# A change to a kernel

A Trainium2 kernel in raw Bass. Each change is traced through the code before it is run; then its result is given, and at the end why.

## The inputs

From the reference program:

~~~python
kernel_name = 'mk_hybrid_d1_jaxref_r4_8a3b77'
~~~

The reference program's inputs, by name, type and shape:

~~~text
L0_attn_a_x: float32 [8, 1024, 256]
L0_attn_a_Wq: float32 [256, 256]
L0_attn_a_Wk: float32 [256, 256]
L0_attn_a_Wv: float32 [256, 256]
L0_attn_a_Wo: float32 [256, 256]
L0_attn_b_maa_x: float32 [256]
L0_attn_b_maa_w: float32 [256]
L0_attn_b_maa_k: float32 [256]
L0_attn_b_maa_v: float32 [256]
L0_attn_b_maa_r: float32 [256]
L0_attn_b_maa_g: float32 [256]
L0_attn_b_maa_w1: float32 [256, 160]
L0_attn_b_maa_w2: float32 [5, 32, 256]
L0_attn_b_Wr: float32 [256, 256]
L0_attn_b_Wk: float32 [256, 256]
L0_attn_b_Wv: float32 [256, 256]
L0_attn_b_Wo: float32 [256, 256]
L0_attn_b_gate_w1: float32 [256, 64]
L0_attn_b_gate_w2: float32 [64, 256]
L0_attn_b_time_decay: float32 [256]
L0_attn_b_decay_w1: float32 [256, 64]
L0_attn_b_decay_w2: float32 [64, 256]
L0_attn_b_u: float32 [4, 64]
L0_attn_b_ln_g: float32 [256]
L0_attn_b_ln_b: float32 [256]
L0_ffn_w_gate: int32 [768, 256]
L0_ffn_w_up: int32 [768, 256]
L0_ffn_w_down: int32 [256, 768]
~~~

## The kernel

This version passes the check below. Parts that the changes do not touch are left out, as marked.

~~~python
import concourse.bass as bass
from concourse import mybir
from contextlib import ExitStack
NB, T, D = 8, 1024, 256
NT = T // 128
HALF = 512
NC = D // 128
NH, DH = 16, 16
HG = 4
NG = NH // HG
HID = 768
NM = HID // 128
DMIX, NMIX = 32, 5
DLOW = 64
WH = 64
NEG = -1.0e38
RING = 6
RUNS = [(0, 3), (3, 2), (5, 1)]
AUG = DH * 6
MIX_ORDER = [0, 4, 3, 1, 2]
LEVELS = 7
ROTATE = [16 * (i // 16) + (i + 8) % 16 for i in range(32)]
def score_units():
    return [(j, f) for j in range(NT) for f in (0, 1) if 128 * j < HALF * (f + 1)]
def max_pieces():
    out = []
    for i in range(NT):
        out.append((i, 0, min(HALF, 128 * (i + 1)), i))
        if i >= 4:
            out.append((i, HALF, 128 * (i + 1) - HALF, NT + i - 4))
    return out
UNITS = score_units()
DIAG_UNITS = [len(UNITS) * g + u for g in range(NG) for u, (j, f) in enumerate(UNITS) if 128 * j >= HALF * f]
PIECES = max_pieces()
NPC = len(PIECES) * HG
KV_ORDER = [0, 2, 1, 3]
DOWN_AT = 6
V_AT = (8, 20)
SLOTS = 7
TURNS = 4
def max_item_of(k):
    return k // len(PIECES), PIECES[k % len(PIECES)]
NSC = NG * NPC
LAG = 12
DELAY = NPC + LAG
AUG_AT = 3
NORM_AT = 6
DEN_AT = LAG + 12
def psum_plan():
    p = []
    def add(b, kind, ns, who):
        p.extend(((b, kind, i), who) for i in ns)
# ... lines 53 to 74 left out
        def ahead(kind, ns, who):
            if nxt is not None:
                add(nxt, kind, ns, who)
# ... lines 78 to 125 left out
PLAN = psum_plan()
NTH = {key: n for n, (key, _) in enumerate(PLAN)}
_seen = {"act": 0, "dve": 0}
RANK = []
# ... lines 130 to 132 left out
def build(nc, x_in, w_at, cs, b_vec, b_mat, ffn_w, consts, out):
    f32, bf16, i32, f32r = mybir.dt.float32, mybir.dt.bfloat16, mybir.dt.int32, mybir.dt.float32r
    ALU, ACT, AX = mybir.AluOpType, mybir.ActivationFunctionType, mybir.AxisListType
    S8 = 1.0 / 127.0
    ctx = ExitStack()
    with ctx:
        def sb(name, shape, dt=f32):
            return ctx.enter_context(nc.sbuf_tensor(name, shape, dt))
        sems = []
        def sem(name):
            s = ctx.enter_context(nc.semaphore(name))
            sems.append(s)
            return s
# ... lines 146 to 148 left out
        xn = attn[:, :, :, :].rearrange("p i g t -> p i (g t)")[:, :, 0:D]
        spare = attn[:, :, :, :].rearrange("p i g t -> p i (g t)")[:, :, D:2 * D]
        rope = sb("rope", [128, 2, T])
# ... lines 152 to 162 left out
        lng = sb("lng", [128, 2, D])
# ... lines 164 to 182 left out
        gst = sb("gst", [128, 8, 6])
        gmv = sb("gmv", [128, 2, 8, 2])
        grs = sb("grs", [128, 2, 8])
        ARENA_AT = -(-nc.sbuf_base // 32) * 32
        ARENA = 125 * 256
        arena = sb("arena", [128, ARENA])
        def region(first, n, dt=f32):
            assert first + n <= ARENA
            a = arena[:, first:first + n]
            return a if dt == f32 else a.bitcast(dt)
        def rounded(name, first, shape):
            assert first + shape[1] * shape[2] <= ARENA
            return nc.alloc_sbuf_tensor_at(name, shape, f32r, offset=ARENA_AT + 4 * first)
        def ct(a):
            return a.rearrange("p (c t) -> p c t", c=NC)
        HIGH = 16384
        LAST = ARENA - 2048
# ... lines 200 to 220 left out
        turned_half = [region(15360 + 512 * k, 512).rearrange("p (a n) -> p a n", a=2) for k in (0, 1)]
        xf = region(HIGH, 4096).rearrange("p (b c t) -> p b c t", b=2, c=NC)
        A = region(HIGH, 4096).rearrange("p (c n h t) -> p c n h t", c=NC, n=NT, h=2)
        qd = region(HIGH + 4096, 4096).rearrange("p (c h t) -> p c h t", c=NC, h=2)
        gt = region(HIGH + 8192, 2048).rearrange("p (i n) -> p i n", i=NT)
        vt = region(HIGH + 10240, 2048).rearrange("p (i n) -> p i n", i=NT)
        spl = [region(at, 3072, bf16).rearrange("p (k s t) -> p k s t", k=4, s=3) for at in (HIGH + 8192, 12288)]
        S = region(HIGH + 12288, 1024).rearrange("p (c n j) -> p c n j", c=NC, n=NT)
        assert HIGH + 13312 <= LAST
        zT = xT[:, :, 1:1 + T]
        ta = [spare[:, 2 * k:2 * k + 2, :] for k in range(4)]
        parts = nc.dram_tensor("parts", (2, 2, 3, DH, NH // 2, T), bf16).ap()
        ones_dram = nc.dram_tensor("ones_dram", (3, NH, T), bf16).ap()
        PB = [ctx.enter_context(nc.psum_tensor(f"PB{i}", [128, 512], f32)) for i in range(8)]
# ... lines 235 to 243 left out
        dve_emptied = sem("dve_emptied")
        x_loaded = [sem(f"x_loaded{i}") for i in (0, 1)]
        x0_loaded = [sem(f"x0_loaded{i}") for i in (0, 1)]
        ln_stat = [sem(f"ln_stat{k}") for k in range(4)]
        ln_aggr = [sem(f"ln_aggr{k}") for k in range(4)]
        ln_eps = [sem(f"ln_eps{k}") for k in range(4)]
        ln_rstd = [sem(f"ln_rstd{k}") for k in range(4)]
        ln_out = [sem(f"ln_out{k}") for k in range(4)]
        resid = [sem(f"resid{k}") for k in range(4)]
        roped = sem("roped")
        rot_chain = sem("rot_chain")
        hi_done = sem("hi_done")
        rem_done = sem("rem_done")
        mid_done = sem("mid_done")
        lo_done = sem("lo_done")
        parts_out = [[sem(f"parts_out{m}_{k}") for k in range(4)] for m in (0, 1)]
        ones_loaded = sem("ones_loaded")
        stacked = [sem(f"stacked{m}") for m in (0, 1)]
        aug_chain = sem("aug_chain")
        aug_loaded = [sem(f"aug_loaded{g}") for g in range(NG)]
        masked = sem("masked")
# ... lines 265 to 279 left out
        tot_done = sem("tot_done")
        q_updated = sem("q_updated")
        k_updated = sem("k_updated")
        s_zeroed = sem("s_zeroed")
        s_chain = sem("s_chain")
        gn_stat = sem("gn_stat")
        gn_aggr = sem("gn_aggr")
        gn_eps = sem("gn_eps")
        gn_rstd = sem("gn_rstd")
        gn_lng = sem("gn_lng")
        gn_chain = sem("gn_chain")
        stored = [sem(f"stored{f}") for f in (0, 1)]
        vp_set = sem("vp_set")
        emptied = {"act": act_emptied, "dve": dve_emptied}
        def bank(b, kind, i):
            return PB[NTH[b, kind, i] % RING]
        def wait_filled(eng, b, kind, i):
            eng.wait_ge(filled, NTH[b, kind, i] + 1)
        def wait_emptied(eng, b, kind, i):
            n = NTH[b, kind, i]
            eng.wait_ge(emptied[PLAN[n][1]], RANK[n])
        def wait_bank(eng, b, kind, i):
            n = NTH[b, kind, i] - RING
            if n >= 0:
                eng.wait_ge(emptied[PLAN[n][1]], RANK[n])
        NW = 2 * NC * HID + NM * D
        WF_AT, WR_AT, ONES_AT = 20 * 1024, 10 * 1024, 26 * 1024
        FLAG_AT = WF_AT - 1
# ... lines 308 to 312 left out
        with nc.Block() as block:
            @block.sync
            def _(sp):
                def load(dst, src):
                    sp.dma_start(dst, src).then_inc(s_w, 16)
# ... lines 318 to 355 left out
            NLOAD = 3 + NH + 2 + 4 + 1 + NMIX + 4 + 1 + 2 + 4 + 3
            @block.gpsimd
            def _(pool):
                pool.memset(wo[:, :, :], 0.0).then_inc(s_zero, 1)
                pool.memset(mw2[:, :, :], 0.0).then_inc(s_zero, 1)
                pool.memset(low2[:, :, :], 0.0).then_inc(s_zero, 1)
                pool.memset(half_neg[:, :], -0.5).then_inc(s_zero, 1)
                pool.memset(xT[:, :, 0:1], 0.0).then_inc(s_zero, 1)
                pool.memset(arena[:, 10000:10001], 0.0).then_inc(s_zero, 1)
                pool.memset(augf[:, :], 0.0).then_inc(s_zero, 1)
                pool.wait_ge(s_zero, 7)
                pool.memset(arena[96:99, ONES_AT:ONES_AT + 512].bitcast(bf16), 1.0).then_inc(s_zero, 1)
            @block.vector
            def _(dve):
# ... lines 370 to 374 left out
                dve.wait_ge(s_split, 2)
                dve.tensor_tensor(arena[:, 0:NW], wf, wr[:, 0, :].bitcast(f32), ALU.subtract).then_inc(s_split, 1)
                dve.wait_ge(s_split, 3)
                dve.tensor_scalar(arena[:, 0:NW], arena[:, 0:NW], 0.0, None, ALU.not_equal).then_inc(s_split, 1)
# ... lines 379 to 399 left out
        def unit(e):
            return e // 4, e // 2 % 2, e % 2
        def halves(a):
            return a.rearrange("p (a n) -> p a n", a=2)
        with nc.Block() as block:
            @block.sync
            def _(sp):
                def rows(a, b, f):
                    return a[b, HALF * f:HALF * f + HALF, :].rearrange("(i p) c -> p i c", p=128)
                def x0_in(p):
                    for f in (0, 1):
                        sp.dma_start(x0[:, 4 * f:4 * f + 4, :], rows(x_in, p, f)).then_inc(x0_loaded[f], 16)
                def x_in_again(b):
                    for f in (0, 1):
                        if b:
                            sp.wait_ge(stored[f], 16 * b)
                        sp.dma_start(xres[:, 4 * f:4 * f + 4, :], rows(x_in, b, f)).then_inc(x_loaded[f], 16)
                def parts_store(p, es):
                    for e in es:
                        m, f, q = unit(e)
                        sp.wait_ge(lo_done, 8 * p + e + 1)
                        for s in range(3):
                            sp.dma_start(parts[m, q, s, :, :, HALF * f:HALF * f + HALF].rearrange("d h t -> h d t"),
                                         spl[m][:, e % 4, s, :]).then_inc(parts_out[m][e % 4], 16)
# ... lines 424 to 449 left out
            @block.gpsimd
            def _(pool):
                def ln_scale(k, b, f):
                    v_, r_ = (mv0, rstd0) if k == 0 else (mv, rstd)
                    pool.wait_ge(ln_aggr[k], 8 * b + 4 * f + 4)
                    v = v_[:, 4 * f:4 * f + 4, 1:2].rearrange("p i a -> p (i a)")
                    pool.tensor_scalar(v, v, 1e-5, 1.0, ALU.add, ALU.mult).then_inc(ln_eps[k], 1)
                    pool.wait_ge(ln_eps[k], 2 * b + f + 1)
                    pool.tensor_tensor(r_[:, 4 * f:4 * f + 4], v, half_neg[:, 0:4], ALU.pow).then_inc(ln_rstd[k], 1)
                ln_scale(0, 0, 0)
                ln_scale(0, 0, 1)
                for b in range(NB):
                    ahead = b + 1 < NB
                    if b:
                        wait_filled(pool, b - 1, "dn3", 3)
                    else:
                        for k in range(4):
                            pool.wait_ge(parts_out[0][k], 48)
                    pool.memset(vp[:, :, :, DH:2 * DH], 0.0).then_inc(vp_set, 1)
                    pool.wait_ge(vp_set, 2 * b + 1)
                    pool.memset(vp[:, :, :, DH:DH + 1], 1.0).then_inc(vp_set, 1)
                    pool.wait_ge(vp_set, 2 * b + 2)
                    def over_sums(g):
                        for f in (0, 1):
                            pool.wait_ge(den_chain, 32 * b + 8 * g + 7 + f)
                            pool.wait_ge(pv_copied, 8 * b + 2 * g + f + 1)
                            a = attn[:, 4 * f:4 * f + 4, g, :]
                            pool.tensor_tensor(a, a, sumT[:, f, :].rearrange("p (i t) -> p i t", i=4),
                                               ALU.mult).then_inc(attn_normed, 1)
                    for U in DIAG_UNITS:
                        g, u = U // len(UNITS), U % len(UNITS)
# ... lines 481 to 489 left out
                    def h_low_part(k, s, e):
                        pool.wait_ge(h_high[s], 2 * NM * b + e + 1)
                        pool.tensor_tensor(hl[:, e % SLOTS, :], turn[:, e % TURNS, :], hh[:, e % SLOTS, :].bitcast(f32),
                                           ALU.subtract).then_inc(h_low[s], 1)
                    for e in range(2 * NM):
                        h_low_part(1, 0, e)
# ... lines 496 to 513 left out
                    for l in range(LEVELS):
# ... lines 515 to 517 left out
                        s2 = src.rearrange("p c (n a) -> p c n a", a=2)
                        pool.tensor_tensor(dst, s2[:, :, :, 0], s2[:, :, :, 1], ALU.mult).then_inc(tot_done, 1)
                        src, at_, n = dst, at_ + n, n // 2
                    wait_filled(pool, b, "vb", 3)
                    pool.memset(A, 0.0).then_inc(a_zeroed, 1)
                    pool.memset(S[:, :, 0, :], 0.0).then_inc(s_zeroed, 1)
                    for l in range(LEVELS):
                        m = 1 << l
                        tm = wdec if l == 0 else tot[:, :, 1024 - 1024 // (m // 2):1024 - 1024 // m]
                        for c in range(NC):
                            wait_filled(pool, b, "level", 4 * l + 2 * c + 1)
                            kv = kk[:, c, :].rearrange("p (n a m) -> p n a m", a=2, m=m)[:, :, 0, :]
                            w = tm[:, c, :].rearrange("p (n a) -> p n a", a=2)[:, :, 1:2].broadcast_to([128, 512 // m, m])
                            if l:
                                pool.wait_ge(k_updated, 2 * LEVELS * b + 2 * (l - 1) + c + 1)
                            pool.tensor_tensor(kv, kv, w, ALU.mult).then_inc(k_updated, 1)
                    for n in range(4):
                        pool.wait_ge(gn_aggr, 32 * b + 8 * n + 8)
                        v = gmv[:, n % 2, :, 1:2].rearrange("p i a -> p (i a)")
                        pool.tensor_scalar(v, v, 0.00064, 1.0, ALU.add, ALU.mult).then_inc(gn_eps, 1)
                        pool.wait_ge(gn_eps, 4 * b + n + 1)
                        pool.tensor_tensor(grs[:, n % 2, :], v, half_neg[:, :], ALU.pow).then_inc(gn_rstd, 1)
                        pool.wait_ge(gn_rstd, 4 * b + n + 1)
                        pool.wait_ge(gn_lng, 4 * b + n + 1)
                        z = xn[:, 2 * n:2 * n + 2, :]
                        zh = z.rearrange("p i (h j) -> p i h j", j=WH)
                        r = grs[:, n % 2, :].rearrange("p (i h a) -> p i h a", i=2, a=1).broadcast_to([128, 2, 4, WH])
                        pool.tensor_tensor(zh, zh, r, ALU.mult).then_inc(gn_chain, 1)
                        pool.wait_ge(gn_chain, 12 * b + 3 * n + 1)
                        pool.tensor_tensor(z, z, lng[:, 1:2, :].broadcast_to([128, 2, D]), ALU.add).then_inc(gn_chain, 1)
                        pool.wait_ge(gn_chain, 12 * b + 3 * n + 2)
                        pool.tensor_tensor(z, z, gt[:, 2 * n:2 * n + 2, :], ALU.mult).then_inc(gn_chain, 1)
                    ln_scale(3, b, 0)
                    ln_scale(3, b, 1)
                    for e in range(2 * NM):
                        h_low_part(3, 1, e)
            @block.scalar
            def _(act):
                def x0T_copy(p, f):
                    for n in (2 * f, 2 * f + 1):
                        wait_filled(act, p, "ln0", n)
                        act.activation(x0T[:, n % 2, HALF * f:HALF * f + HALF], bank(p, "ln0", n)[:, :],
                                       ACT.Copy).then_inc(act_emptied, 1)
                def high(p, e):
                    act.wait_ge(roped, 8 * p + e + 1)
                    act.activation(halves(spl[e // 4][:, e % 4, 0, :]), ta[e % 4], ACT.Copy).then_inc(hi_done, 1)
                def mid(p, e):
                    act.wait_ge(rem_done, 8 * p + e + 1)
                    act.activation(halves(spl[e // 4][:, e % 4, 1, :]), ta[e % 4], ACT.Copy).then_inc(mid_done, 1)
                def split_pair(p, e):
                    high(p, e)
                    high(p, e + 1)
                    mid(p, e)
                    mid(p, e + 1)
# ... lines 572 to 587 left out
                    def pv_out(g):
                        act.wait_ge(pv_units, (NG * b + g + 1) * len(UNITS))
                        for f in (0, 1):
                            act.activation(attn[:, 4 * f:4 * f + 4, g, :],
                                           PB[6 + f][:, :].rearrange("p (i t) -> p i t", i=4),
                                           ACT.Copy).then_inc(pv_copied, 1)
# ... lines 594 to 605 left out
                    def xT_copy(ns):
                        for n in ns:
                            f, c = n // 2, n % 2
                            wait_filled(act, b, "ln2", n)
                            act.activation(xT[:, c, 1 + HALF * f:1 + HALF * f + HALF], bank(b, "ln2", n)[:, :],
                                           ACT.Copy).then_inc(act_emptied, 1)
                    def ffn(k, s):
                        def x_parts(ns):
                            for n in ns:
                                f, c = n // 2, n % 2
                                wait_filled(act, b, f"ln{k}", n)
                                act.activation(xh[:, c, HALF * f:HALF * f + HALF], bank(b, f"ln{k}", n)[:, :],
                                               ACT.Copy).then_inc(x_high[s], 1)
                        def h_part(e):
                            wait_emptied(act, b, f"gu{k}", 2 * e + 1)
                            if e >= SLOTS:
                                wait_filled(act, b, f"dn{k}", 1)
                            act.activation(hh[:, e % SLOTS, :], turn[:, e % TURNS, :], ACT.Copy).then_inc(h_high[s], 1)
# ... lines 624 to 639 left out
                    def lora_out(ns):
                        for n in ns:
                            l, f = n % 2, n // 2
                            wait_filled(act, b, "lora", n)
                            act.activation(lora[:, l, HALF * f:HALF * f + HALF], bank(b, "lora", n)[:, :],
                                           ACT.Tanh).then_inc(act_emptied, 1)
# ... lines 646 to 654 left out
                    def hidden_out(kind, r):
                        for f in (0, 1):
                            wait_filled(act, b, kind, f)
                            act.activation(th[r:r + 64, HALF * f:HALF * f + HALF], bank(b, kind, f)[r:r + 64, :],
                                           ACT.Tanh).then_inc(act_emptied, 1)
# ... lines 660 to 716 left out
            def _(dve):
                def ln_tile(k, i, src, st):
                    dve.bn_stats(st[:, i, :], src[:, i, :]).then_inc(ln_stat[k], 1)
                def ln_means(k, b, f, st, v_):
                    dve.wait_ge(ln_stat[k], 8 * b + 4 * f + 4)
                    for i in range(4 * f, 4 * f + 4):
                        dve.bn_aggr(v_[:, i, :], st[:, i, :]).then_inc(ln_aggr[k], 1)
                def ln_norm(k, b, f, src, dst, v_, r_):
                    dve.wait_ge(ln_aggr[k], 8 * b + 4 * f + 4)
                    dve.wait_ge(ln_rstd[k], 2 * b + f + 1)
                    for i in range(4 * f, 4 * f + 4):
                        dve.tensor_scalar(dst[:, i, :], src[:, i, :], v_[:, i, 0:1], r_[:, i:i + 1],
                                          ALU.subtract, ALU.mult).then_inc(ln_out[k], 1)
                def x0_means(p, f):
                    dve.wait_ge(x0_loaded[f], 16 * (p + 1))
                    for i in range(4 * f, 4 * f + 4):
                        ln_tile(0, i, x0, stats0)
                    ln_means(0, p, f, stats0, mv0)
                def x0_norm(p, f):
                    ln_norm(0, p, f, x0, spare, mv0, rstd0)
                def rotary(p, e):
                    f = e // 2 % 2
                    ps = halves(bank(p, "qk", e)[:, :])
                    cos, sin = (halves(rope[:, r, HALF * f:HALF * f + HALF]) for r in (0, 1))
                    main, turned = ta[e % 4], turned_half[e % 2]
                    if e >= 4:
                        dve.wait_ge(lo_done, 8 * p + e - 3)
                    if e >= 2:
                        dve.wait_ge(roped, 8 * p + e - 1)
                    wait_filled(dve, p, "qk", e)
                    dve.stream_shuffle(turned, ps, ROTATE).then_inc(rot_chain, 1)
                    dve.tensor_tensor(main, ps, cos, ALU.mult).then_inc(dve_emptied, 1)
                    dve.wait_ge(rot_chain, 16 * p + 2 * e + 1)
                    dve.tensor_tensor(turned, turned, sin, ALU.mult).then_inc(rot_chain, 1)
                    wait_emptied(dve, p, "qk", e)
                    dve.wait_ge(rot_chain, 16 * p + 2 * e + 2)
                    dve.tensor_tensor(main, main, turned, ALU.add).then_inc(roped, 1)
                def remainder(p, e):
                    dve.wait_ge(hi_done, 8 * p + e + 1)
                    dve.tensor_tensor(ta[e % 4], ta[e % 4], halves(spl[e // 4][:, e % 4, 0, :]),
                                      ALU.subtract).then_inc(rem_done, 1)
                def low(p, e):
                    dve.wait_ge(mid_done, 8 * p + e + 1)
                    dve.tensor_tensor(halves(spl[e // 4][:, e % 4, 2, :]), ta[e % 4], halves(spl[e // 4][:, e % 4, 1, :]),
                                      ALU.subtract).then_inc(lo_done, 1)
                def pair(what, p, e):
                    what(p, e)
                    what(p, e + 1)
# ... lines 765 to 771 left out
                for b in range(NB):
                    ahead = b + 1 < NB
                    def residual(kind, n, s, scale=None):
                        wait_filled(dve, b, kind, n)
                        a = xres[:, 2 * n:2 * n + 2, :].rearrange("p i c -> p (i c)")
                        if scale is None:
                            dve.tensor_tensor(a, bank(b, kind, n)[:, :], a, ALU.add).then_inc(dve_emptied, 1)
                        else:
                            dve.scalar_tensor_tensor(out=a, in0=bank(b, kind, n)[:, :], scalar=scale, in1=a,
                                                     op0=ALU.mult, op1=ALU.add).then_inc(dve_emptied, 1)
                        wait_emptied(dve, b, kind, n)
                        dve.engine_nop().then_inc(resid[s], 1)
# ... lines 784 to 786 left out
                    def ln_half(k, f):
                        ln_means(k, b, f, stats, mv)
                        ln_norm(k, b, f, xres, xn, mv, rstd)
                    def max_piece(g, k):
                        h, (i, s0, n, col) = max_item_of(k)
                        wait_filled(dve, b, "max", g * NPC + k)
                        dve.reduce_max(mxp[:, g % 2, h, col:col + 1], bank(b, "max", g * NPC + k)[:, 0:n],
                                       axis=AX.X).then_inc(dve_emptied, 1)
                    def den(g, step):
                        for f in (0, 1):
# ... lines 797 to 814 left out
                    def aug_out(g):
                        wait_filled(dve, b, "aug", g)
                        if g >= 2:
                            dve.wait_ge(aug_loaded[g - 2], 48 * (b + 1))
                        elif b:
                            dve.wait_ge(aug_loaded[g + 2], 48 * b)
                        dve.tensor_copy(augT[:, g % 2, :], bank(b, "aug", g)[0:96, 0:64].bitcast(bf16)).then_inc(dve_emptied, 1)
                    for g in range(NG):
                        for k in range(NPC):
# ... lines 824 to 832 left out
                        dve.wait_ge(aug_chain, ac + 1)
                        dve.tensor_scalar(aug[:, 0, :, :], mg[:, :, 0:8], -1.0, None, ALU.mult).then_inc(aug_chain, 1)
                        dve.wait_ge(aug_chain, ac + 2)
                        dve.scalar_tensor_tensor(out=af, in0=mg[:, :, 0:8], scalar=-1.0, in1=aug[:, 0, :, :],
                                                 op0=ALU.mult, op1=ALU.subtract).then_inc(aug_chain, 1)
                        dve.wait_ge(aug_chain, ac + 3)
                        dve.tensor_copy(aug[:, 1, :, :], af).then_inc(aug_chain, 1)
                        dve.wait_ge(aug_chain, ac + 4)
                        dve.tensor_tensor(af, af, aug[:, 1, :, :], ALU.subtract).then_inc(aug_chain, 1)
                        dve.wait_ge(aug_chain, ac + 5)
                        dve.tensor_copy(aug[:, 2, :, :], af).then_inc(aug_chain, 1)
# ... lines 844 to 847 left out
                    def x_low(k, s, ns):
                        for n in ns:
                            f, c = n // 2, n % 2
                            cols = slice(HALF * f, HALF * f + HALF)
                            dve.wait_ge(x_high[s], 4 * b + n + 1)
                            dve.tensor_tensor(xl[:, c, cols], bank(b, f"ln{k}", n)[:, :], xh[:, c, cols].bitcast(f32),
                                              ALU.subtract).then_inc(dve_emptied, 1)
                    for n in range(4):
                        if n == 3:
# ... lines 857 to 862 left out
                    def gate(k, s, e):
                        u = turn[:, e % TURNS, :]
                        dve.wait_ge(tanh_done[s], 2 * NM * b + e + 1)
                        dve.scalar_tensor_tensor(out=u, in0=u, scalar=1.0,
                                                 in1=bank(b, f"gu{k}", 2 * e)[:, :], op0=ALU.add,
                                                 op1=ALU.mult).then_inc(dve_emptied, 1)
                        wait_filled(dve, b, f"gu{k}", 2 * e + 1)
                        wait_emptied(dve, b, f"gu{k}", 2 * e)
                        dve.tensor_tensor(u, bank(b, f"gu{k}", 2 * e + 1)[:, :], u, ALU.mult).then_inc(dve_emptied, 1)
                    def down(k, n):
                        residual(f"dn{k}", n, k, 0.5 * S8 * S8 * S8)
# ... lines 874 to 889 left out
                    def differences(n):
                        f, c = n // 2, n % 2
                        cols = slice(HALF * f, HALF * f + HALF)
                        now = xT[:, c, 1 + HALF * f:1 + HALF * f + HALF]
                        wait_emptied(dve, b, "ln2", n)
                        dve.tensor_tensor(xx[:, c, cols], xT[:, c, cols], now, ALU.subtract).then_inc(xx_done, 1)
                        dve.wait_ge(xx_done, 4 * b + n + 1)
                        dve.scalar_tensor_tensor(out=xxx[:, c, cols], in0=xx[:, c, cols], scalar=vec[:, 0, c:c + 1],
                                                 in1=now, op0=ALU.mult, op1=ALU.add).then_inc(xxx_done, 1)
                    def mixed(n):
                        mi, f, c = n // 4, n // 2 % 2, n % 2
                        cols = slice(HALF * f, HALF * f + HALF)
                        if mi == 2:
                            wait_filled(dve, b, "dech", 1)
                        if mi == 3:
                            wait_filled(dve, b, "gateh", 1)
                        if mi == 4:
                            wait_filled(dve, b, "r", 3)
                        wait_filled(dve, b, "mix", n)
                        fi = MIX_ORDER[mi]
                        dve.scalar_tensor_tensor(out=xf[:, mi % 2, c, cols], in0=bank(b, "mix", n)[:, :],
                                                 scalar=vec[:, 1 + fi, c:c + 1], in1=xx[:, c, cols],
                                                 op0=ALU.add, op1=ALU.mult).then_inc(dve_emptied, 1)
                    differences(0)
                    differences(1)
                    down(1, 2)
                    down(1, 3)
                    ln_means(2, b, 1, stats, mv)
                    ln_norm(2, b, 1, xres, xn, mv, rstd)
                    if ahead:
                        pair(rotary, b + 1, 0)
                    differences(2)
                    differences(3)
                    for n in range(4 * NMIX):
                        mixed(n)
                        if ahead:
                            if n == 1:
                                pair(remainder, b + 1, 0)
                                x0_means(b + 1, 1)
                            if n == 3:
                                pair(low, b + 1, 0)
                            if n == 7:
                                x0_norm(b + 1, 1)
# ... lines 933 to 938 left out
                    for c in range(NC):
                        wait_emptied(dve, b, "k", 2 + c)
                        dve.tensor_scalar(ku[:, c, :], kk[:, c, :], vec[:, 7, c:c + 1], None, ALU.mult).then_inc(ku_done, 1)
                    dve.wait_ge(a_zeroed, b + 1)
                    for n in range(8):
# ... lines 944 to 946 left out
                        dve.copy_predicated(a, dmask[:, :].rearrange("p (a t) -> p a t", a=1).broadcast_to([128, 4, 128]),
                                            bank(b, "diag", n)[:, :].rearrange("p (a t) -> p a t", a=4)).then_inc(dve_emptied, 1)
                    dve.wait_ge(tot_done, LEVELS * (b + 1))
                    for l in range(LEVELS):
                        m = 1 << l
                        tm = wdec if l == 0 else tot[:, :, 1024 - 1024 // (m // 2):1024 - 1024 // m]
                        for c in range(NC):
                            for q in (0, 1):
# ... lines 955 to 962 left out
                                dve.copy_predicated(a, mk, bank(b, "level", n)[:, :].rearrange("p (a b m) -> p a b m", a=8, m=m)
                                                    ).then_inc(dve_emptied, 1)
                            for h in (0, 1):
                                p = slice(64 * h, 64 * h + 64)
                                qv = qd[p, c, h, :].rearrange("p (n s m) -> p n s m", s=2, m=m)[:, :, 1, :]
                                w = tm[p, c, :].rearrange("p (n s) -> p n s", s=2)[:, :, 0:1].broadcast_to([64, 512 // m, m])
                                if l:
                                    dve.wait_ge(q_updated, 4 * LEVELS * b + 4 * (l - 1) + 2 * c + h + 1)
                                dve.tensor_tensor(qv, qv, w, ALU.mult).then_inc(q_updated, 1)
                    dve.wait_ge(s_zeroed, b + 1)
                    for ch in range(NT - 1):
                        for c in range(NC):
                            n = 2 * c + ch // 4
                            wait_filled(dve, b, "kv", n)
                            if ch:
                                dve.wait_ge(s_chain, 14 * b + 2 * (ch - 1) + c + 1)
                            kv = bank(b, "kv", n)[:, WH * (ch % 4):WH * (ch % 4) + WH]
                            dve.scalar_tensor_tensor(out=S[:, c, ch + 1, :], in0=S[:, c, ch, :],
                                                     scalar=tot[:, c, 1008 + ch:1009 + ch], in1=kv,
                                                     op0=ALU.mult, op1=ALU.add).then_inc(s_chain, 1)
                            if ch in (3, NT - 2):
                                dve.wait_ge(s_chain, 14 * b + 2 * ch + c + 1)
                                dve.engine_nop().then_inc(dve_emptied, 1)
                    for n in range(4):
                        wait_filled(dve, b, "y", n)
                        if n >= 2:
                            dve.wait_ge(gn_chain, 12 * b + 3 * (n - 2) + 1)
                        ps = bank(b, "y", n)[:, :].rearrange("p (a j) -> p a j", j=WH)
                        for a in range(8):
                            dve.bn_stats(gst[:, a, :], ps[:, a, :]).then_inc(gn_stat, 1)
                        dve.wait_ge(gn_stat, 32 * b + 8 * n + 8)
                        for a in range(8):
                            dve.bn_aggr(gmv[:, n % 2, a, :], gst[:, a, :]).then_inc(gn_aggr, 1)
                        dve.wait_ge(gn_aggr, 32 * b + 8 * n + 8)
                        z = xn[:, 2 * n:2 * n + 2, :]
                        dve.tensor_tensor(z.rearrange("p i (h j) -> p i h j", j=WH),
                                          bank(b, "y", n)[:, :].rearrange("p (i h j) -> p i h j", i=2, j=WH),
                                          gmv[:, n % 2, :, 0:1].rearrange("p (i h) a -> p i h a", i=2).broadcast_to([128, 2, 4, WH]),
                                          ALU.subtract).then_inc(dve_emptied, 1)
                        wait_emptied(dve, b, "y", n)
                        dve.tensor_tensor(z, z, lng[:, 0:1, :].broadcast_to([128, 2, D]), ALU.mult).then_inc(gn_lng, 1)
                    if ahead:
                        pair(rotary, b + 1, 4)
                    for n in range(4):
                        if n == 2 and ahead:
                            pair(rotary, b + 1, 6)
                        if n == 3:
                            if ahead:
                                pair(remainder, b + 1, 6)
                            x_low(3, 1, (0, 1))
                        residual("ob", n, 2)
# ... lines 1014 to 1025 left out
            def _(pe):
# ... lines 1027 to 1029 left out
                def transposes(b, kind, src, need, each, ns):
                    for n in ns:
                        f, c = n // 2, n % 2
                        wait_bank(pe, b, kind, n)
                        for j in range(4):
                            i = 4 * f + j
                            pe.wait_ge(need, 8 * b + i + 1)
                            last = pe.transpose(bank(b, kind, n)[:, 128 * j:128 * j + 128],
                                                src[:, i, 128 * c:128 * c + 128], ident[:, :])
                        last.then_inc(filled, 1)
                def transpose_x0(p, f):
                    transposes(p, "ln0", spare, ln_out[0], 1, (2 * f, 2 * f + 1))
                def qk_item(p, e):
                    m, f, q = unit(e)
                    wait_emptied(pe, p, "ln0", 2 * f + 1)
                    wait_bank(pe, p, "qk", e)
                    w0 = D * q + 128 * m
                    for c in range(NC):
                        last = mm(bank(p, "qk", e)[:, :], wqkv[:, c, w0:w0 + 128], x0T[:, c, HALF * f:HALF * f + HALF],
                                  start=(c == 0), stop=(c == NC - 1))
                    last.then_inc(filled, 1)
                def v_item(p, n):
                    wait_bank(pe, p, "v", n)
                    for a in (0, 1):
                        i = 2 * n + a
                        for c in range(NC):
                            last = mm(bank(p, "v", n)[:, D * a:D * a + D], x0T[:, c, 128 * i:128 * i + 128],
                                      wqkv[:, c, 2 * D:3 * D], start=(c == 0), stop=(c == NC - 1))
                    last.then_inc(filled, 1)
# ... lines 1059 to 1066 left out
                for b in range(NB):
                    ahead = b + 1 < NB
                    def transpose_x(k, ns):
                        transposes(b, f"ln{k}", xn, ln_out[k], 1, ns)
                    def max_item(g, k):
                        h, (i, s0, n, col) = max_item_of(k)
                        h += g * HG
                        wait_bank(pe, b, "max", g * NPC + k)
                        ps = bank(b, "max", g * NPC + k)
                        diag = s0 + n == 128 * (i + 1)
                        last = mm(ps[:, 0:n], qst[0:AUG, h, 128 * i:128 * i + 128], kst[0:AUG, h, s0:s0 + n],
                                  start=True, stop=not diag)
                        if diag:
                            last = mm(ps[:, n - 128:n], identb[:, :], causal[:, :], start=False, stop=True)
                        last.then_inc(filled, 1)
                    def score_item(g, k):
                        u, h = k // HG, g * HG + k % HG
                        j, f = UNITS[u]
                        t0 = max(HALF * f, 128 * j)
                        n = HALF * (f + 1) - t0
                        wait_bank(pe, b, "score", g * NPC + k)
                        ps = bank(b, "score", g * NPC + k)
                        mm(ps[:, 0:n], kst[0:AUG + 3, h, 128 * j:128 * j + 128], qst[0:AUG + 3, h, t0:t0 + n],
                           start=True, stop=True).then_inc(filled, 1)
                    def pv(g, u):
# ... lines 1092 to 1094 left out
                        U = g * len(UNITS) + u
# ... lines 1096 to 1104 left out
                    for t in range(NSC + DELAY):
# ... lines 1106 to 1117 left out
                        if t >= DELAY:
# ... lines 1119 to 1125 left out
                            U = (t - DELAY) // HG
# ... lines 1127 to 1130 left out
                    def out_proj(n, a, gs):
                        for g in gs:
                            last = mm(bank(b, "o", n)[:, D * a:D * a + D], attn[:, 2 * n + a, g, :], wo[:, g, :],
                                      start=(g == 0), stop=(g == NG - 1))
                        return last
# ... lines 1136 to 1200 left out
                    def mix_item(n):
                        mi, q = n // 4, n % 4
                        f, co = q // 2, q % 2
                        fi = MIX_ORDER[mi]
                        wait_emptied(pe, b, "lora", 2 * f + 1)
                        wait_bank(pe, b, "mix", n)
                        mm(bank(b, "mix", n)[:, :], mw2[:, fi, 128 * co:128 * co + 128],
                           lora[:, fi // 4, HALF * f:HALF * f + HALF], start=True, stop=True).then_inc(filled, 1)
                    def mix_items(first, n):
                        for q in range(first, first + n):
                            mix_item(q)
                    def lora_item(n):
                        l, f = n % 2, n // 2
                        pe.wait_ge(xxx_done, 4 * b + 2 * f + 2)
                        wait_bank(pe, b, "lora", n)
                        for c in range(NC):
                            last = mm(bank(b, "lora", n)[:, :], mw1[:, c, 32 * l:32 * l + 128],
                                      xxx[:, c, HALF * f:HALF * f + HALF], start=(c == 0), stop=(c == NC - 1))
                        last.then_inc(filled, 1)
                    def hidden(kind, r, w0, slot, n0):
                        for f in (0, 1):
                            pe.wait_ge(mix_added, 20 * b + 4 * n0 + 2 * f + 2)
                            wait_bank(pe, b, kind, f)
                            for c in range(NC):
                                last = mm(bank(b, kind, f)[r:r + 64, :], low1[:, c, w0:w0 + DLOW],
                                          xf[:, slot, c, HALF * f:HALF * f + HALF], start=(c == 0), stop=(c == NC - 1))
                            last.then_inc(filled, 1)
                    def channel_major(kind, w0, slot, n0):
                        for n in range(4):
                            co, f = n % 2, n // 2
                            pe.wait_ge(mix_added, 20 * b + 4 * n0 + 2 * f + 2)
                            wait_bank(pe, b, kind, n)
                            for c in range(NC):
                                last = mm(bank(b, kind, n)[:, :], bm[:, c, w0 + 128 * co:w0 + 128 * co + 128],
                                          xf[:, slot, c, HALF * f:HALF * f + HALF], start=(c == 0), stop=(c == NC - 1))
                            last.then_inc(filled, 1)
                    def qk_ahead(es):
                        if ahead:
                            for e in es:
                                qk_item(b + 1, e)
# ... lines 1241 to 1273 left out
                    def gate_item(n):
                        wait_bank(pe, b, "g", n)
                        for a in (0, 1):
                            last = mm(bank(b, "g", n)[:, D * a:D * a + D], th[:, 128 * (2 * n + a):128 * (2 * n + a) + 128],
                                      low2[:, 0, :], start=True, stop=True)
                        last.then_inc(filled, 1)
# ... lines 1280 to 1329 left out
                    for n in range(4):
                        wait_bank(pe, b, "y", n)
                        pe.wait_ge(s_chain, 14 * b + 2 * (2 * n + 1))
                        for a in (0, 1):
                            ch = 2 * n + a
                            for hd in range(4):
                                c, h = hd // 2, hd % 2
                                o = bank(b, "y", n)[:, D * a + WH * hd:D * a + WH * hd + WH]
                                last = mm(o, A[:, c, ch, h, :], vt[:, ch, WH * hd:WH * hd + WH], start=True, stop=(ch == 0))
                                if ch:
                                    last = mm(o, qd[:, c, h, 128 * ch:128 * ch + 128], S[:, c, ch, :], start=False, stop=True)
                        last.then_inc(filled, 1)
                    for f in (0, 1):
                        qk_ahead((4 + 2 * f, 5 + 2 * f))
                        pe.wait_ge(gn_chain, 12 * b + 6 * f + 6)
                        for c in range(NC):
                            n = 2 * f + c
                            wait_bank(pe, b, "zt", n)
                            for j in range(4):
                                last = pe.transpose(bank(b, "zt", n)[:, 128 * j:128 * j + 128],
                                                    xn[:, 4 * f + j, 128 * c:128 * c + 128], ident[:, :])
                            last.then_inc(filled, 1)
                        wait_emptied(pe, b, "zt", 2 * f + 1)
                        for n in (2 * f, 2 * f + 1):
# ... lines 1354 to 1366 left out
def kernel(**inputs):
# ... lines 1368 to 1385 left out
    sin = np.concatenate([-np.sin(ang), np.sin(ang)], 1).T
    arrays["cos"] = np.tile(cos, (128 // DH, 1)).astype(np.float32)
    arrays["sin"] = np.tile(sin, (128 // DH, 1)).astype(np.float32)
# ... lines 1389 to 1398 left out
    d = {k: nc.dram_tensor(k, v.shape, mybir.dt.from_np(v.dtype), kind="ExternalInput").ap() for k, v in arrays.items()}
    out = nc.dram_tensor("out", (NB, T, D), mybir.dt.float32, kind="ExternalOutput").ap()
# ... lines 1401 to 1406 left out
~~~

## The check

Each version is built for the chip and then run in the instruction-level simulator with its race detector on. The run must end, and the outputs must be finite and agree with the reference within bounds. A version can fail by a data race, a semaphore race, a deadlock, NaN or inf, wrong values, a read of memory that it has not written, or a refusal by the build. The simulator fills memory that was never written with NaN and refuses most reads of bytes that still belong to an earlier tile.

## Change 1, to the kernel above

~~~diff
--- before.py
+++ after.py
@@ -252,6 +252,7 @@
         resid = [sem(f"resid{k}") for k in range(4)]
         roped = sem("roped")
         rot_chain = sem("rot_chain")
+        rot_sin = sem("rot_sin")
         hi_done = sem("hi_done")
         rem_done = sem("rem_done")
         mid_done = sem("mid_done")
@@ -286,8 +287,9 @@
         gn_aggr = sem("gn_aggr")
         gn_eps = sem("gn_eps")
         gn_rstd = sem("gn_rstd")
-        gn_lng = sem("gn_lng")
-        gn_chain = sem("gn_chain")
+        gn_centred = sem("gn_centred")
+        gn_scaled = sem("gn_scaled")
+        gn_gated = sem("gn_gated")
         stored = [sem(f"stored{f}") for f in (0, 1)]
         vp_set = sem("vp_set")
         emptied = {"act": act_emptied, "dve": dve_emptied}
@@ -456,8 +458,18 @@
                     pool.tensor_scalar(v, v, 1e-5, 1.0, ALU.add, ALU.mult).then_inc(ln_eps[k], 1)
                     pool.wait_ge(ln_eps[k], 2 * b + f + 1)
                     pool.tensor_tensor(r_[:, 4 * f:4 * f + 4], v, half_neg[:, 0:4], ALU.pow).then_inc(ln_rstd[k], 1)
+                def turn_in(p, e):
+                    main, turned = ta[e % 4], turned_half[e % 2]
+                    sin = halves(rope[:, 1, HALF * (e // 2 % 2):HALF * (e // 2 % 2) + HALF])
+                    pool.wait_ge(rot_chain, 12 * p + e + 5)
+                    pool.tensor_tensor(turned, turned, sin, ALU.mult).then_inc(rot_sin, 1)
+                    pool.wait_ge(rot_sin, 4 * p + e - 3)
+                    wait_emptied(pool, p, "qk", e)
+                    pool.tensor_tensor(main, main, turned, ALU.add).then_inc(roped, 1)
                 ln_scale(0, 0, 0)
                 ln_scale(0, 0, 1)
+                for e in range(4, 8):
+                    turn_in(0, e)
                 for b in range(NB):
                     ahead = b + 1 < NB
                     if b:
@@ -531,23 +543,26 @@
                             if l:
                                 pool.wait_ge(k_updated, 2 * LEVELS * b + 2 * (l - 1) + c + 1)
                             pool.tensor_tensor(kv, kv, w, ALU.mult).then_inc(k_updated, 1)
+                    def gate_norm(n):
+                        pool.wait_ge(gn_scaled, 32 * b + 8 * n + 8)
+                        z = xn[:, 2 * n:2 * n + 2, :]
+                        pool.tensor_tensor(z, z, gt[:, 2 * n:2 * n + 2, :], ALU.mult).then_inc(gn_gated, 1)
                     for n in range(4):
                         pool.wait_ge(gn_aggr, 32 * b + 8 * n + 8)
                         v = gmv[:, n % 2, :, 1:2].rearrange("p i a -> p (i a)")
                         pool.tensor_scalar(v, v, 0.00064, 1.0, ALU.add, ALU.mult).then_inc(gn_eps, 1)
                         pool.wait_ge(gn_eps, 4 * b + n + 1)
                         pool.tensor_tensor(grs[:, n % 2, :], v, half_neg[:, :], ALU.pow).then_inc(gn_rstd, 1)
-                        pool.wait_ge(gn_rstd, 4 * b + n + 1)
-                        pool.wait_ge(gn_lng, 4 * b + n + 1)
-                        z = xn[:, 2 * n:2 * n + 2, :]
-                        zh = z.rearrange("p i (h j) -> p i h j", j=WH)
-                        r = grs[:, n % 2, :].rearrange("p (i h a) -> p i h a", i=2, a=1).broadcast_to([128, 2, 4, WH])
-                        pool.tensor_tensor(zh, zh, r, ALU.mult).then_inc(gn_chain, 1)
-                        pool.wait_ge(gn_chain, 12 * b + 3 * n + 1)
-                        pool.tensor_tensor(z, z, lng[:, 1:2, :].broadcast_to([128, 2, D]), ALU.add).then_inc(gn_chain, 1)
-                        pool.wait_ge(gn_chain, 12 * b + 3 * n + 2)
-                        pool.tensor_tensor(z, z, gt[:, 2 * n:2 * n + 2, :], ALU.mult).then_inc(gn_chain, 1)
+                        if n:
+                            gate_norm(n - 1)
+                    gate_norm(3)
+                    if ahead:
+                        turn_in(b + 1, 4)
+                        turn_in(b + 1, 5)
                     ln_scale(3, b, 0)
+                    if ahead:
+                        turn_in(b + 1, 6)
+                        turn_in(b + 1, 7)
                     ln_scale(3, b, 1)
                     for e in range(2 * NM):
                         h_low_part(3, 1, e)
@@ -746,11 +761,12 @@
                     wait_filled(dve, p, "qk", e)
                     dve.stream_shuffle(turned, ps, ROTATE).then_inc(rot_chain, 1)
                     dve.tensor_tensor(main, ps, cos, ALU.mult).then_inc(dve_emptied, 1)
-                    dve.wait_ge(rot_chain, 16 * p + 2 * e + 1)
-                    dve.tensor_tensor(turned, turned, sin, ALU.mult).then_inc(rot_chain, 1)
-                    wait_emptied(dve, p, "qk", e)
-                    dve.wait_ge(rot_chain, 16 * p + 2 * e + 2)
-                    dve.tensor_tensor(main, main, turned, ALU.add).then_inc(roped, 1)
+                    if e < 4:
+                        dve.wait_ge(rot_chain, 12 * p + 2 * e + 1)
+                        dve.tensor_tensor(turned, turned, sin, ALU.mult).then_inc(rot_chain, 1)
+                        wait_emptied(dve, p, "qk", e)
+                        dve.wait_ge(rot_chain, 12 * p + 2 * e + 2)
+                        dve.tensor_tensor(main, main, turned, ALU.add).then_inc(roped, 1)
                 def remainder(p, e):
                     dve.wait_ge(hi_done, 8 * p + e + 1)
                     dve.tensor_tensor(ta[e % 4], ta[e % 4], halves(spl[e // 4][:, e % 4, 0, :]),
@@ -917,9 +933,11 @@
                     ln_means(2, b, 1, stats, mv)
                     ln_norm(2, b, 1, xres, xn, mv, rstd)
                     if ahead:
-                        pair(rotary, b + 1, 0)
+                        rotary(b + 1, 0)
                     differences(2)
                     differences(3)
+                    if ahead:
+                        rotary(b + 1, 1)
                     for n in range(4 * NMIX):
                         mixed(n)
                         if ahead:
@@ -983,24 +1001,40 @@
                             if ch in (3, NT - 2):
                                 dve.wait_ge(s_chain, 14 * b + 2 * ch + c + 1)
                                 dve.engine_nop().then_inc(dve_emptied, 1)
-                    for n in range(4):
+                    def head(n, k):
+                        return xn[:, 2 * n + k // 4, WH * (k % 4):WH * (k % 4) + WH]
+                    def norm_sums(n):
                         wait_filled(dve, b, "y", n)
+                        if n:
+                            dve.wait_ge(gn_aggr, 32 * b + 8 * n)
+                        for k in range(8):
+                            dve.bn_stats(gst[:, k, :], bank(b, "y", n)[:, WH * k:WH * k + WH]).then_inc(gn_stat, 1)
                         if n >= 2:
-                            dve.wait_ge(gn_chain, 12 * b + 3 * (n - 2) + 1)
-                        ps = bank(b, "y", n)[:, :].rearrange("p (a j) -> p a j", j=WH)
-                        for a in range(8):
-                            dve.bn_stats(gst[:, a, :], ps[:, a, :]).then_inc(gn_stat, 1)
+                            dve.wait_ge(gn_scaled, 32 * b + 8 * n - 8)
                         dve.wait_ge(gn_stat, 32 * b + 8 * n + 8)
-                        for a in range(8):
-                            dve.bn_aggr(gmv[:, n % 2, a, :], gst[:, a, :]).then_inc(gn_aggr, 1)
+                        for k in range(8):
+                            dve.bn_aggr(gmv[:, n % 2, k, :], gst[:, k, :]).then_inc(gn_aggr, 1)
+                    def norm_centre(n):
                         dve.wait_ge(gn_aggr, 32 * b + 8 * n + 8)
-                        z = xn[:, 2 * n:2 * n + 2, :]
-                        dve.tensor_tensor(z.rearrange("p i (h j) -> p i h j", j=WH),
-                                          bank(b, "y", n)[:, :].rearrange("p (i h j) -> p i h j", i=2, j=WH),
-                                          gmv[:, n % 2, :, 0:1].rearrange("p (i h) a -> p i h a", i=2).broadcast_to([128, 2, 4, WH]),
-                                          ALU.subtract).then_inc(dve_emptied, 1)
+                        for k in range(8):
+                            last = dve.scalar_tensor_tensor(out=head(n, k), in0=bank(b, "y", n)[:, WH * k:WH * k + WH],
+                                                            scalar=gmv[:, n % 2, k, 0:1], in1=lng[:, 0, WH * (k % 4):WH * (k % 4) + WH],
+                                                            op0=ALU.subtract, op1=ALU.mult)
+                            last.then_inc(gn_centred if k < 7 else dve_emptied, 1)
+                    def norm_scale(n):
+                        dve.wait_ge(gn_rstd, 4 * b + n + 1)
+                        dve.wait_ge(gn_centred, 28 * b + 7 * n + 7)
                         wait_emptied(dve, b, "y", n)
-                        dve.tensor_tensor(z, z, lng[:, 0:1, :].broadcast_to([128, 2, D]), ALU.mult).then_inc(gn_lng, 1)
+                        for k in range(8):
+                            dve.scalar_tensor_tensor(out=head(n, k), in0=head(n, k), scalar=grs[:, n % 2, k:k + 1],
+                                                     in1=lng[:, 1, WH * (k % 4):WH * (k % 4) + WH],
+                                                     op0=ALU.mult, op1=ALU.add).then_inc(gn_scaled, 1)
+                    norm_sums(0)
+                    for n in range(4):
+                        norm_centre(n)
+                        if n < 3:
+                            norm_sums(n + 1)
+                        norm_scale(n)
                     if ahead:
                         pair(rotary, b + 1, 4)
                     for n in range(4):
@@ -1341,7 +1375,7 @@
                         last.then_inc(filled, 1)
                     for f in (0, 1):
                         qk_ahead((4 + 2 * f, 5 + 2 * f))
-                        pe.wait_ge(gn_chain, 12 * b + 6 * f + 6)
+                        pe.wait_ge(gn_gated, 4 * b + 2 * f + 2)
                         for c in range(NC):
                             n = 2 * f + c
                             wait_bank(pe, b, "zt", n)
~~~

### Trace

1. Hunks in order:
 - New semaphore `rot_sin`. `gn_lng` and `gn_chain` go; `gn_centred`, `gn_scaled` and `gn_gated` come.
 - Pool gains `turn_in(p, e)` for e = 4..7, on `ta`, `turned_half`, `rope`, `rot_chain`, `rot_sin` and `roped`. It is called before the loop for p = 0, and around `ln_scale(3, b, ...)` for b + 1.
 - Pool's group norm keeps eps and pow. Its three passes become `gate_norm` on `xn` and `gt`.
 - DVE `rotary` does its last two ops only for e < 4, with stride 12.
 - DVE moves `rotary(b + 1, 1)` behind `differences(3)`.
 - DVE group norm becomes `norm_sums`, `norm_centre` and `norm_scale` on `gst`, `gmv`, `grs`, `lng`, `xn` and the y banks.
 - PE waits `gn_gated` before the zt transposes.

2. `rot_chain` values. Per p, e = 0..3 add two each (8) and e = 4..7 add one each (4), total 12. DVE waits `12 * p + 2 * e + 1`: e=0 gives 12p+1, after its shuffle; e=3 gives 12p+7, after its shuffle. The second wait, 12p+8 for e=3, follows the sin product. Pool waits `12 * p + e + 5`: e=4 gives 12p+9, exactly its shuffle; e=7 gives 12p+12. For p=7, e=7 the value is 96, the final total. All increments come from DVE.

3. `rot_sin`: four per p, all by Pool. `4 * p + e - 3` gives 4p+1 for e=4 and 4p+4 for e=7, so Pool's read of its own `turned` waits for completion of the product. That matches the Trainium skill's GPSIMD reference, which says consecutive Pool instructions are no barrier between cores.

4. Is `main` complete when Pool adds? DVE writes it with `tensor_tensor(main, ps, cos, ALU.mult).then_inc(dve_emptied, 1)`, and Pool does `wait_emptied(pool, p, "qk", e)`. Pool's operands are `ta`, `turned_half` and `rope`, all SBUF; it never touches `ps`. The shapes are the same [128, 2, 256] halves that DVE used.

5. `roped` now has two writers. Can a count be met by the wrong one? DVE supplies 8p+1..8p+4 and Pool 8p+5..8p+8. Pool's add for e=4 follows `rot_chain` 12p+9 and the emptied count of qk 4, both from DVE instructions issued after the e=3 add. The Trainium skill states that the VectorE queue is strict FIFO and that engine-attached increments fire at completion, so those later completions stand behind the e=3 add. The passing code leans on the same relation when the cosine product's increment alone releases a bank that the shuffle also read. In the other direction, the next p's e=0 add on DVE comes after `remainder` for e=7, whose `hi_done` wait stands on `roped` 8p+8. The counts are ordered.

6. Reuse of `turned_half`. Shuffle e=6 waits `roped` >= 8p+5, which is Pool's e=4 add, the last reader of slot 0. Shuffle e=7 waits 8p+6, for slot 1. Shuffle e=4 waits 8p+3, DVE's e=2 add. The next p's e=0 has no such wait, but the earlier `remainder` for e=6 and 7 already observed those Pool adds through `hi_done`. For `ta[e % 4]`, the unchanged `lo_done` wait covers e >= 4.

7. Could moved Pool work in slot 1 meet the FFN 3 buffers? `pair(remainder, b + 1, 6)` precedes `x_low(3, 1, (0, 1))`, so every product built from `xl` comes after Pool's e=7 add. Where `xh` sits (lines 200 to 220) is left out.

8. Deadlock at the batch tail. Pool order: gate_norm(3), turn 4, turn 5, ln_scale(3,b,0), turn 6, turn 7, ln_scale(3,b,1). DVE order: scale(3), rotary 4 and 5, ob 0 and 1, rotary 6 and 7, ob 2, remainder 6 and 7, x_low, ob 3. Turns 4 and 5 need only rotary 4 and 5. ln_scale(3,b,0) needs `ln_aggr[3]` at 8b+4. Is that issued before DVE blocks on remainder 6? `x_low(3, 1, (0, 1))` reads the ln3 banks made from half-0 norms, and between `n == 3` and that read only the remainder pair stands, so the half-0 means must lie earlier on DVE. Then turns 6 and 7 proceed and release `hi_done`. The exact tail lines 1014 to 1025 and Act's order are left out.

9. Startup. Pool runs turn_in(0, 4..7) after both `ln_scale(0, 0, f)`. DVE's rotary 4..7 for p=0 needs no later Pool operation: `lo_done` comes from DVE, and Act serves `hi_done` and `mid_done`. Pool's next wait, `parts_out[0]`, concerns m=0 (e = 0..3), so the longer Pool prefix does not hold it back.

10. `rotary(b + 1, 1)` moved. `dve_emptied` order remains qk 0, qk 1, mix 0, since `differences` increments only `xx_done` and `xxx_done`; RANK stays true. A cycle would need Act to wait for `roped` 8p+2 before `xT_copy` of ln2 2 and 3, or PE to need qk 1 emptied before those transposes. Act's calls (lines 646 to 654) and `psum_plan` are partly left out; no printed line closes such a cycle.

11. Group norm counts. `gn_aggr` and `gn_scaled` get 32 per b, `gn_centred` 28, `gn_gated` 4. DVE order: S0, C0, S1, X0, C1, S2, X1, C2, S3, X2, C3, X3. S1 waits `gn_aggr` 32b+8 before refilling `gst`. S2 waits `gn_scaled` 32b+8, which X0 supplied earlier; S3 waits 32b+16, from X1. X0 waits `gn_rstd` 4b+1, which Pool gives after `gn_aggr` 32b+8 without anything from X0. Pool at n=1: aggr 32b+16, pow, then gate_norm(0) at `gn_scaled` 32b+8. The last, gate_norm(3), waits 32b+32. No cycle.

12. Reuse of `gmv[:, n % 2]` and `grs`. Aggregation n=2 follows X0's completion, and X0 followed Pool's pow(0) and centre(0). Pool rewrites `grs` slot 0 only after aggr(2), hence after X0 read it. Pool changes the variance column in place while centring reads column 0: disjoint bytes.

13. In-place heads. `norm_scale` waits `gn_centred` 28b+7n+7 for k = 0..6 and `wait_emptied(dve, b, "y", n)` for k=7. The bank is released at k=7; earlier PSUM reads stand before it on the same FIFO, as with the shuffle in step 5. Each op has one PSUM tensor input, or two SBUF inputs starting at partition 0, so the VectorE quadrant and PSUM input limits hold.

14. Values. `head(n, k)` is row k//4, columns 64(k%4), and bank columns 64k equal D*a + WH*hd with k = 4a+hd. Centring yields (y - mean) * lng0 and scaling multiplies by rstd and adds lng1, the old formula. For k=7: row 2n+1, columns 192..255, bank columns 448..511.

15. Gate and PE. Pool's product touches `xn` after all eight scales. `gt` is older than the y chain, and Pool still arrives through DVE's wait on filled y. PE waits 4b+2 for f=0 and 4b+4 for f=1, after gates 0,1 and 2,3, the rows 4f..4f+3 it reads.

16. Weighing: the riskiest new access is Pool's in-place add into `ta` with the shared `roped` count; `wait_emptied(pool, p, "qk", e)` and the `rot_chain` value 12p+e+5 close it. The remaining exposure is a cycle through left-out Act or PE order, or strictness about two writers of `roped`. The forecast is a pass.

Verdict before the run: it passes the check (chance of passing: 82 in 100).

### Result

The version passed the check. It also gave the right result on a Trainium2 chip.

## Why change 1 passed

A near version deadlocked:

~~~text
DeadlockException: Deadlock detected!
simulate(): machine quiescent with 26 timeline(s) still parked — deadlock:
  core 0 I-10509: parked on SemWait { wait: SyncWait { sync_type: semaphore, id: 189, ant_name: Some("gn_rstd"), wait_mode: sem_ge_imm, wait_value: Some(4), wait_reg: None }, receive_overhead_ns: 11 }
  core 0 I-1152: parked on SemWait { wait: SyncWait { sync_type: semaphore, id: 139, ant_name: Some("rot_chain"), wait_mode: sem_ge_imm, wait_value: Some(21), wait_reg: None }, receive_overhead_ns: 35 }
[cut]
~~~

From that version to this one:

~~~diff
--- before.py
+++ after.py
@@ -556,14 +556,12 @@
                         if n:
                             gate_norm(n - 1)
-                            if ahead and n > 1:
-                                turn_in(b + 1, n + 2)
+                    gate_norm(3)
                     if ahead:
-                        gate_norm(3)
-                        ln_scale(3, b, 0)
+                        turn_in(b + 1, 4)
+                        turn_in(b + 1, 5)
+                    ln_scale(3, b, 0)
+                    if ahead:
                         turn_in(b + 1, 6)
                         turn_in(b + 1, 7)
-                    else:
-                        gate_norm(3)
-                        ln_scale(3, b, 0)
                     ln_scale(3, b, 1)
                     for e in range(2 * NM):
~~~

The easiest break was the place of `turn_in(b + 1, 4)` on Pool. That call waits for a `rot_chain` value that DVE reaches only in `pair(rotary, b + 1, 4)`, after the whole group-norm loop. The loop ends in `norm_scale(3)`, which first needs Pool's fourth pow through `dve.wait_ge(gn_rstd, 4 * b + n + 1)`.

This version runs all four pow steps and `gate_norm(3)`, and only then `turn_in(b + 1, 4)`. When Pool parks on `rot_chain`, it thus owes DVE no group-norm increment that DVE needs to reach `pair(rotary, b + 1, 4)`. Turns 6 and 7 stand behind `ln_scale(3, b, 0)`.

The near version called `turn_in(b + 1, n + 2)` inside the loop. At b = 0, n = 2 this is e = 4, and its wait is 12·1 + 4 + 5 = 21, the value in the message. Pool had then issued three pow steps, so `gn_rstd` could reach 3. DVE in `norm_scale(3)` waits for 4, also the value in the message. Each stood in front of the other's increment. The message does not name the engines; the two values fit these waits.

The deciding rule comes from the code: each engine's wait holds back its later instructions, so the producer's increment must not lie behind a wait that its consumer can satisfy only after receiving that increment. The chip run was right as well; the near version on a chip is not run.

The trace in hindsight. The forecast was right. Steps 8 and 11 decided it. Step 11 shows each `gn_rstd` increment given without need of the matching scale, and step 8 lists Pool's turns after gate_norm(3) with "Turns 4 and 5 need only rotary 4 and 5". Step 16 ranked the in-place add into `ta` as riskiest; the near run shows that the call's position was the tighter point.

Steps 7, 8 and 10 left doubts on unprinted lines: where `xh` sits, the DVE tail and Act's order, and `psum_plan`. The pass settles the cycles of steps 8 and 10 and shows no reported race for step 7. The two writers of `roped` from step 5 were accepted too.

To carry over. When part of a chain moves to another engine, write both engines' orders side by side and check that the new wait does not stand before an increment which the other engine needs to reach the awaited instruction; here that was the last `gn_rstd` before the first `turn_in`.
